# A change to a kernel

A Trainium2 kernel in Tile for eight cores. Each change is traced through the code before it is run; then its result is given, and at the end why.

## The inputs

From the reference program:

~~~python
kernel_name = 'mk_xattn_ffn_d1_seqx_r4_b990bf'
~~~

The reference program's inputs, by name, type and shape, before any split over the cores:

~~~text
x: bfloat16 [4, 512, 512]
ctx_2048: bfloat16 [4, 1024, 512]
L0_xattn_Wq: bfloat16 [512, 512]
L0_xattn_Wg: bfloat16 [512, 512]
L0_xattn_bg: bfloat16 [512]
L0_xattn_Wkv: bfloat16 [1024, 512]
L0_xattn_Wo: bfloat16 [512, 512]
L0_ffn_Wr: bfloat16 [512, 8]
L0_ffn_We: bfloat16 [8, 512, 512]
L0_ffn_be: bfloat16 [8, 512]
~~~

## The kernel

This version passes the check below.

~~~python
import contextlib
from concourse import bass, mybir
from concourse.libnrt import (
    PhysicalAddress,
    get_dma_mask_from_physical,
    logical_to_physical_core_id,
)
BF = mybir.dt.bfloat16
F32 = mybir.dt.float32
AF = mybir.ActivationFunctionType
ALU = mybir.AluOpType
WARM = 20
def input_shard_spec():
    return {
        "x": (("core_a", "core_b"), "hbm", None),
        "ctx_2048": (("core_a", "core_b"), "hbm", None),
        "L0_xattn_Wq": (("core_b", "hbm"), None),
        "L0_xattn_Wg": (("core_b", "hbm"), None),
        "L0_xattn_Wo": (("core_a", "core_b", "hbm"), None),
    }
def kernel(tc, ins, outs):
    ET = mybir.EngineType
    with tc.manual_schedule(engines={ET.PE, ET.Activation, ET.DVE, ET.SP, ET.Pool}):
        _body(tc, ins, outs)
def _body(tc, ins, outs):
    nc = tc.nc
    out = outs[0]
    x, ctx = ins["x"], ins["ctx_2048"]
    Wq, Wg, bg = ins["L0_xattn_Wq"], ins["L0_xattn_Wg"], ins["L0_xattn_bg"]
    Wkv, Wo = ins["L0_xattn_Wkv"], ins["L0_xattn_Wo"]
    Wr, We, be = ins["L0_ffn_Wr"], ins["L0_ffn_We"], ins["L0_ffn_be"]
    groups = [list(range(8))]
    with (
        tc.sbuf_pool(name="const", bufs=1) as cp,
        tc.sbuf_pool(name="work", bufs=2) as wp,
        tc.psum_pool(name="ps", bufs=4) as pp,
        contextlib.ExitStack() as es,
    ):
        def mm_tile(shape, name):
            return pp.tile(shape, F32, tag="mm", bufs=4, name=name)
        def tp_tile(shape, name, dt=BF):
            return pp.tile(shape, dt, tag="tp", bufs=2, name=name)
        ctx_sb = cp.tile([128, 4, 512], BF, name="ctx_sb")
        wkv_sb = cp.tile([128, 8, 512], BF, name="wkv_sb")
        x_sb = cp.tile([128, 2, 512], BF, name="x_sb")
        w2_sb = cp.tile([128, 2, 512], BF, name="w2_sb")
        wo_sb = cp.tile([64, 512], BF, name="wo_sb")
        we_sb = [cp.tile([128, 4, 512], BF, name=f"we_sb{e}") for e in range(8)]
        wr_sb = cp.tile([128, 4, 8], BF, name="wr_sb")
        be_sb = cp.tile([16, 512], BF, name="be_sb")
        bg4 = cp.tile([4, 128], BF, name="bg4")
        def rows(ap):
            return ap.rearrange("(j p) d -> p j d", p=128)
        ctx_r, wkv_r = rows(ctx[0]), rows(Wkv)
        nc.scalar.dma_start(out=ctx_sb[:, 0, :], in_=ctx_r[:, 0, :])
        nc.sync.dma_start(out=wkv_sb[:, 0:2, :], in_=wkv_r[:, 0:2, :])
        nc.sync.dma_start(out=wkv_sb[:, 2:4, :], in_=wkv_r[:, 2:4, :])
        nc.scalar.dma_start(out=ctx_sb[:, 1, :], in_=ctx_r[:, 1, :])
        nc.sync.dma_start(out=wkv_sb[:, 4:6, :], in_=wkv_r[:, 4:6, :])
        nc.sync.dma_start(out=wkv_sb[:, 6:8, :], in_=wkv_r[:, 6:8, :])
        nc.sync.dma_start(out=ctx_sb[:, 2:4, :], in_=ctx_r[:, 2:4, :])
        nc.sync.dma_start(out=w2_sb[:, 0, :], in_=Wq[:, :])
        nc.sync.dma_start(out=w2_sb[:, 1, :], in_=Wg[:, :])
        nc.sync.dma_start(out=wo_sb[:], in_=Wo[:, :])
        nc.sync.dma_start(out=x_sb[:], in_=rows(x[0]))
        nc.sync.dma_start(out=bg4[:], in_=bg.rearrange("(g p) -> g p", p=128))
        nc.sync.dma_start(out=wr_sb[:], in_=rows(Wr))
        def load_expert(e, after=None):
            ld = nc.sync.dma_start(out=we_sb[e][:], in_=rows(We[e]))
            if after is not None:
                tc.add_manual_dep(
                    ld.ins, after.ins.name,
                    mybir.DependencyInfo(mybir.DependencyClass.Sync, mybir.DependencyReason.DATA),
                    reason="the exchange goes first on the DMA engines")
        ident = cp.tile([128, 128], BF, name="ident")
        ones = cp.tile([128, 128], BF, name="ones")
        mhalf = cp.tile([128, 1], F32, name="mhalf")
        nc.vector.memset(ones[:], 1.0)
        nc.vector.memset(mhalf[:], -0.5)
        nc.gpsimd.affine_select(
            out=ident[:], in_=ones[:], compare_op=ALU.is_equal, fill=0.0, base=0,
            pattern=[[-1, 128]], channel_multiplier=1,
        )
        bd = cp.tile([128, 4, 128], BF, name="bd")
        ksc = cp.tile([128, 64], BF, name="ksc")
        nc.vector.memset(bd[:], 0.0)
        nc.vector.memset(ksc[:], 0.0)
        va = [cp.tile([128, 16, 33], BF, name=f"va{s}") for s in range(4)]
        for s in range(4):
            nc.gpsimd.memset(va[s][:, :, 32:33], 1.0)
        zero8 = cp.tile([128, 8], F32, name="zero8")
        nc.vector.memset(zero8[:], 0.0)
        nmean_w = cp.tile([128, 1], BF, name="nmean_w")
        nc.vector.memset(nmean_w[:], -1.0 / 512.0)
        nc.gpsimd.memset(be_sb[:], 0.0)
        nc.sync.dma_start(out=be_sb[0:8, :], in_=be[:, :])
        sel = cp.tile([16, 8, 128], BF, name="sel")
        nc.gpsimd.tensor_copy(out=sel[:], in_=ident[0:16, 8:16].unsqueeze(2).to_broadcast([16, 8, 128]))
        load_expert(0)
        load_expert(1)
        warm = mm_tile([128, 128], "warm")
        for _ in range(WARM):
            nc.tensor.matmul(warm[:], lhsT=ones[:], rhs=ones[:], start=True, stop=True)
        dve_pid = nc.vector.partition_id()
        def evac(eng, dst, src):
            if eng == "v":
                nc.vector.tensor_copy(out=dst, in_=src)
            else:
                nc.scalar.copy(out=dst, in_=src)
        def transpose_pair(w_nat, ot0, wT, col0):
            ps = pp.tile([128, 4, 256], BF, tag="mm", bufs=4, name="w_ps")
            for o in range(2):
                for dt in range(4):
                    nc.tensor.transpose(
                        ps[:, dt, o * 128 : o * 128 + 128], w_nat[:, ot0 + o, dt * 128 : dt * 128 + 128], ident[:])
            evac("v", wT[:, 0:2, col0 : col0 + 256], ps[:, 0:2, :])
            evac("a", wT[:, 2:4, col0 : col0 + 256], ps[:, 2:4, :])
        def transpose_rows(src, dst, eng):
            ps = tp_tile([128, 4, 128], "tp_ps")
            for dt in range(4):
                nc.tensor.transpose(ps[:, dt, :], src[:, dt * 128 : dt * 128 + 128], ident[:])
            evac(eng, dst, ps[:])
        chunks = [(0, 0, 512), (1, 0, 256), (1, 256, 256)]
        wall = cp.tile([128, 8, 772], BF, name="wall")
        kva = cp.tile([128, 8, 132], BF, name="kva")
        allr = [cp.tile([128, 7, n], BF, name=f"allr{c}") for c, (t, f0, n) in enumerate(chunks)]
        cc = es.enter_context(tc.collective(
            replica_groups=groups, shared_outs=[wall[:], kva[:]] + [a[:] for a in allr], sems=2 + len(chunks)))
        wkT = cp.tile([128, 4, 512], BF, name="wkT")
        wvT = cp.tile([128, 4, 512], BF, name="wvT")
        ctxT = [cp.tile([128, 4, 128], BF, name=f"ctxT{s}") for s in range(4)]
        kvpool = tc.psum_pool(name="kvpool", bufs=1)
        kp_ = kvpool.__enter__()
        kvps = kp_.tile([128, 4, 33], F32, name="kvps")
        def k_mm(s):
            kp = mm_tile([128, 512], "kp")
            for dt in range(4):
                nc.tensor.matmul(kp[:], lhsT=ctxT[s][:, dt, :], rhs=wkT[:, dt, :], start=dt == 0, stop=dt == 3)
            return kp
        def k_ev(kp):
            ek = wp.tile([128, 512], BF, name="ek")
            nc.scalar.activation(ek[:], kp[:], AF.Exp)
            rk = wp.tile([128, 512], BF, name="rk")
            nc.vector.tensor_scalar(out=rk[:], in0=ek[:], scalar1=1.0, scalar2=None, op0=ALU.min)
            kf = wp.tile([128, 512], BF, name="kf", bufs=4)
            nc.vector.scalar_tensor_tensor(out=kf[:], in0=kp[:], scalar=0.0, in1=rk[:], op0=ALU.max, op1=ALU.add)
            return kf
        def v_tile(s):
            vp = mm_tile([128, 16, 32], "vp")
            for dt in range(4):
                nc.tensor.matmul(vp[:], lhsT=ctxT[s][:, dt, :], rhs=wvT[:, dt, :], start=dt == 0, stop=dt == 3)
            nc.scalar.copy(out=va[s][:, :, 0:32], in_=vp[:])
        def kv_acc(s, kf):
            for g in range(4):
                for j in range(4):
                    h = 4 * g + j
                    nc.tensor.matmul(
                        kvps[32 * j : 32 * j + 32, g, :], lhsT=kf[:, h * 32 : h * 32 + 32], rhs=va[s][:, h, :],
                        start=(s == 0 and g == 0), stop=(s == 3), skip_group_check=True,
                    )
        def stats(src):
            st = wp.tile([128, 6], F32, name="bn_st")
            nc.vector.bn_stats(out=st[:], in_=src)
            mv = wp.tile([128, 2], F32, name="bn_mv")
            nc.vector.bn_aggr(out=mv[:], in_=st[:])
            return mv
        def rstd(mv):
            ve = wp.tile([128, 1], F32, name="bn_ve")
            nc.gpsimd.tensor_scalar_add(ve[:], mv[:, 1:2], 1e-5)
            rs = wp.tile([128, 1], F32, name="bn_rs")
            nc.gpsimd.tensor_tensor(out=rs[:], in0=ve[:], in1=mhalf[:], op=ALU.pow)
            return rs
        transpose_pair(wkv_sb, 0, wkT, 0)
        transpose_rows(ctx_sb[:, 0, :], ctxT[0][:], "a")
        transpose_pair(wkv_sb, 2, wkT, 256)
        transpose_rows(ctx_sb[:, 1, :], ctxT[1][:], "a")
        transpose_pair(wkv_sb, 4, wvT, 0)
        kp0 = k_mm(0)
        transpose_pair(wkv_sb, 6, wvT, 256)
        w1_sb = cp.tile([128, 512], BF, name="w1_sb")
        nc.vector.tensor_copy(out=w1_sb[:], in_=w2_sb[:, bass.ds(dve_pid // 4, 1), :].rearrange("p o f -> p (o f)"))
        kf0 = k_ev(kp0)
        kp1 = k_mm(1)
        v_tile(0)
        transpose_rows(ctx_sb[:, 2, :], ctxT[2][:], "a")
        wsend = cp.tile([128, 772], BF, name="wsend")
        wps = tp_tile([128, 768], "wps")
        for dt in range(4):
            nc.tensor.transpose(
                wps[:, dt * 128 : dt * 128 + 128],
                w1_sb[:, dt * 128 : dt * 128 + 128], ident[:])
        for dt in range(4):
            nc.tensor.transpose(
                wps[:, 512 + dt * 64 : 576 + dt * 64], wo_sb[:, dt * 128 : dt * 128 + 128], ident[0:64, 0:64])
        wms = tp_tile([128, 4], "wms", F32)
        for dt in range(4):
            nc.tensor.matmul(
                wms[:, dt : dt + 1], lhsT=wo_sb[:, dt * 128 : dt * 128 + 128], rhs=nmean_w[0:64, :], start=True, stop=True)
        nc.vector.tensor_copy(out=wsend[:, 0:768], in_=wps[:])
        nc.vector.tensor_copy(out=wsend[:, 768:772], in_=wms[:])
        inc = cc.remote_dma_broadcast_einops(wall[:], wsend[:], remote_sem=cc.sems[0], repeat="R p f -> S p R f")
        cc.wait_inc(cc.sems[0], inc, acquire=[wall[:]])
        load_expert(2, cc.last_trigger)
        kf1 = k_ev(kp1)
        transpose_rows(ctx_sb[:, 3, :], ctxT[3][:], "v")
        mvs_x = [stats(x_sb[:, t, :]) for t in range(2)]
        rss_x = [rstd(mv) for mv in mvs_x]
        nmx8 = []
        for t in range(2):
            nm = wp.tile([128, 1], F32, name="nmx8")
            nc.vector.tensor_scalar(out=nm[:], in0=mvs_x[t][:, 0:1], scalar1=-0.125, scalar2=None, op0=ALU.mult)
            nmx8.append(nm)
        v_tile(1)
        kp2 = k_mm(2)
        kv_acc(0, kf0)
        xns = []
        for t in range(2):
            xn = wp.tile([128, 512], BF, name="xn")
            nc.vector.tensor_scalar(out=xn[:], in0=x_sb[:, t, :], scalar1=mvs_x[t][:, 0:1], scalar2=rss_x[t][:], op0=ALU.subtract, op1=ALU.mult)
            xns.append(xn)
        kf2 = k_ev(kp2)
        kp3 = k_mm(3)
        v_tile(2)
        kv_acc(1, kf1)
        kf3 = k_ev(kp3)
        v_tile(3)
        xnT = cp.tile([128, 4, 256], BF, name="xnT")
        transpose_rows(xns[0][:], xnT[:, :, 0:128], "a")
        kv_acc(2, kf2)
        transpose_rows(xns[1][:], xnT[:, :, 128:256], "v")
        kv_acc(3, kf3)
        kvc = cp.tile([128, 4, 33], BF, name="kvc")
        nc.vector.tensor_copy(out=kvc[:], in_=kvps[:])
        kvpool.__exit__(None, None, None)
        inc = cc.remote_dma_broadcast_einops(
            kva[:], kvc[:].rearrange("p g e -> p (g e)"), remote_sem=cc.sems[1], repeat="R p f -> S p R f")
        cc.wait_inc(cc.sems[1], inc, acquire=[kva[:]])
        load_expert(3, cc.last_trigger)
        for e in range(4, 8):
            load_expert(e)
        bgT = cp.tile([128, 4], F32, name="bgT")
        bps = tp_tile([128, 4], "bps")
        nc.tensor.transpose(bps[:], bg4[:], ident[0:4, 0:4])
        nc.scalar.mul(bgT[:], bps[:], 0.5)
        qf = cp.tile([128, 4, 256], BF, name="qf")
        th = cp.tile([128, 4, 256], BF, name="th")
        def q_proj(g2):
            qp = mm_tile([128, 2, 256], "qp")
            for gg in range(2):
                g = g2 * 2 + gg
                for dt in range(4):
                    nc.tensor.matmul(qp[:, gg, :], lhsT=wall[:, g, dt * 128 : dt * 128 + 128], rhs=xnT[:, dt, :], start=dt == 0, stop=dt == 3)
            return qp
        def q_exp(qp):
            eq = wp.tile([128, 2, 256], BF, name="eq")
            nc.scalar.activation(eq[:], qp[:], AF.Exp)
            return eq
        def q_phi(g2, qp, eq):
            rq = wp.tile([128, 2, 256], BF, name="rq")
            nc.vector.tensor_scalar(out=rq[:], in0=eq[:], scalar1=1.0, scalar2=None, op0=ALU.min)
            nc.vector.scalar_tensor_tensor(out=qf[:, 2 * g2 : 2 * g2 + 2, :], in0=qp[:], scalar=0.0, in1=rq[:], op0=ALU.max, op1=ALU.add)
        def g_proj(g2):
            gp = mm_tile([128, 2, 256], "gp")
            for gg in range(2):
                g = g2 * 2 + gg
                for dt in range(4):
                    nc.tensor.matmul(gp[:, gg, :], lhsT=wall[:, 4 + g, dt * 128 : dt * 128 + 128], rhs=xnT[:, dt, :], start=dt == 0, stop=dt == 3)
            for gg in range(2):
                g = g2 * 2 + gg
                nc.scalar.activation(th[:, g, :], gp[:, gg, :], AF.Tanh, bias=bgT[:, g : g + 1], scale=0.5)
        qp0 = q_proj(0)
        qp1 = q_proj(1)
        eq0, eq1 = q_exp(qp0), q_exp(qp1)
        q_phi(0, qp0, eq0)
        g_proj(0)
        kvs = cp.tile([128, 4, 33], BF, name="kvs")
        pair = (dve_pid // 2) * 2
        nc.vector.tensor_tensor(
            out=kvs[:].rearrange("p g e -> p (g e)"), in0=kva[:, bass.ds(pair, 1), :].rearrange("p o f -> p (o f)"),
            in1=kva[:, bass.ds(pair + 1, 1), :].rearrange("p o f -> p (o f)"), op=ALU.add)
        for j in range(4):
            p = slice(32 * j, 32 * j + 32)
            nc.vector.tensor_copy(
                out=ksc[p, j : j + 61 : 20], in_=kvs[p, :, 32:33].rearrange("p g o -> p (g o)"))
        q_phi(1, qp1, eq1)
        for j in range(4):
            p = slice(32 * j, 32 * j + 32)
            evac("v" if j < 2 else "a", bd[p, :, 32 * j : 32 * j + 32], kvs[p, :, 0:32])
        g_proj(1)
        oppool = tc.psum_pool(name="oppool", bufs=1)
        op_ = oppool.__enter__()
        ops = [op_.tile([128, 512], F32, name=f"op{t}") for t in range(2)]
        agT = [cp.tile([128, 4, 128], BF, name=f"agT{t}") for t in range(2)]
        dn = tp_tile([128, 2, 16], "dn", F32)
        for t in range(2):
            for g in range(4):
                nc.tensor.matmul(dn[:, t, :], lhsT=qf[:, g, t * 128 : t * 128 + 128], rhs=ksc[:, g * 16 : g * 16 + 16], start=g == 0, stop=g == 3)
        de = wp.tile([128, 32], F32, name="de")
        nc.vector.tensor_scalar(out=de[:], in0=dn[:].rearrange("p t h -> p (t h)"), scalar1=1e-6, scalar2=2.0, op0=ALU.add, op1=ALU.mult)
        zr = wp.tile([128, 32], BF, name="zr")
        with nc.allow_low_precision("z is a matmul operand"):
            nc.vector.reciprocal(out=zr[:], in_=de[:])
        zx = [wp.tile([128, 512], BF, name=f"zx{t}") for t in range(2)]
        for t in range(2):
            nc.scalar.copy(
                out=zx[t][:].rearrange("p (h e) -> p h e", e=32),
                in_=zr[:, t * 16 : t * 16 + 16].unsqueeze(2).to_broadcast([128, 16, 32]))
        tgs = []
        def att_num(t):
            ts = slice(t * 128, t * 128 + 128)
            num = mm_tile([128, 4, 128], "num")
            for g in range(4):
                nc.tensor.matmul(num[:, g, :], lhsT=bd[:, g, :], rhs=qf[:, g, ts], start=True, stop=True)
            tg = wp.tile([128, 4, 128], F32, name="tg")
            nc.vector.scalar_tensor_tensor(out=tg[:], in0=th[:, :, ts], scalar=1.0, in1=num[:], op0=ALU.add, op1=ALU.mult)
            tgs.append(tg)
        def att_z(t):
            nc.tensor.matmul(ops[t][:], lhsT=ident[:], rhs=x_sb[:, t, :], start=True, stop=False, skip_group_check=True)
            zb = mm_tile([128, 4, 128], "zb")
            for g in range(4):
                nc.tensor.matmul(zb[:, g, :], lhsT=zx[t][:, g * 128 : g * 128 + 128], rhs=ident[:], start=True, stop=True)
            nc.vector.tensor_tensor(out=agT[t][:], in0=tgs[t][:], in1=zb[:], op=ALU.mult)
        att_num(0)
        att_num(1)
        att_z(0)
        att_z(1)
        mvs, rss, hls, x2Ts, loTs, lgs = {}, {}, {}, {}, {}, {}
        def o_proj(t):
            op = ops[t][:]
            for g in range(4):
                nc.tensor.matmul(
                    op.rearrange("p (r o) -> p r o", o=64), lhsT=agT[t][:, g, :],
                    rhs=wall[:, :, 512 + g * 64 : 576 + g * 64], start=False, stop=g == 3, skip_group_check=True)
        nmeans = {}
        def mean(t):
            mm = tp_tile([128, 8], "mm8", F32)
            for g in range(4):
                nc.tensor.matmul(mm[:], lhsT=agT[t][:, g, :], rhs=wall[:, :, 768 + g], start=g == 0, stop=g == 3)
            nmean = wp.tile([128, 1], F32, name="nmean")
            junk = wp.tile([128, 8], F32, name="junk8")
            nc.vector.scalar_tensor_tensor(
                out=junk[:], in0=mm[:], scalar=nmx8[t][:], in1=zero8[:], op0=ALU.add, op1=ALU.add, accum_out=nmean[:])
            nmeans[t] = nmean
        def ln2_hi(t):
            hi = wp.tile([128, 512], BF, name="hi")
            nc.scalar.activation(hi[:], ops[t][:], AF.Identity, bias=nmeans[t][:], scale=1.0)
            hls[t] = hi
        def ln2_stats(t):
            mvs[t] = stats(ops[t][:])
            rss[t] = rstd(mvs[t])
        def ln2_lo(t):
            lo = wp.tile([128, 512], BF, name="lo")
            nc.vector.scalar_tensor_tensor(
                out=lo[:], in0=ops[t][:], scalar=mvs[t][:, 0:1], in1=hls[t][:], op0=ALU.subtract, op1=ALU.subtract)
            return lo
        def x2_tr(t, src, dst, eng):
            d = wp.tile([128, 4, 128], BF, name=dst)
            transpose_rows(src[:], d[:], eng)
            return d
        def logits(t):
            lg = tp_tile([128, 8], "lg", F32)
            for dt in range(4):
                nc.tensor.matmul(lg[:], lhsT=x2Ts[t][:, dt, :], rhs=wr_sb[:, dt, :], start=dt == 0, stop=False)
            for dt in range(4):
                nc.tensor.matmul(lg[:], lhsT=loTs[t][:, dt, :], rhs=wr_sb[:, dt, :], start=False, stop=dt == 3)
            lgs[t] = lg
        gts, gbs = {}, {}
        def router(t):
            lg, rs = lgs[t], rss[t]
            ls = wp.tile([128, 8], F32, name="ls")
            nc.vector.tensor_scalar(out=ls[:], in0=lg[:], scalar1=rs[:], scalar2=None, op0=ALU.mult)
            m8 = wp.tile([128, 8], F32, name="m8")
            nc.vector.max(out=m8[:], in_=ls[:])
            nm = wp.tile([128, 1], F32, name="nm")
            nc.vector.tensor_scalar(out=nm[:], in0=m8[:, 0:1], scalar1=-1.0, scalar2=None, op0=ALU.mult)
            ex = wp.tile([128, 8], F32, name="ex")
            nc.scalar.activation(ex[:], ls[:], AF.Exp, bias=nm[:], scale=1.0)
            yield
            nc.vector.memset(m8[:, 2:8], 3.0e38)
            mr = wp.tile([128, 8], F32, name="mr")
            nc.vector.match_replace(out=mr[:], in_to_replace=m8[:], in_values=ls[:], imm_value=-3.0e38)
            ge = wp.tile([128, 8], F32, name="ge")
            sm = wp.tile([128, 1], F32, name="sm")
            nc.vector.scalar_tensor_tensor(out=ge[:], in0=mr[:], scalar=-2.9e38, in1=ex[:], op0=ALU.is_lt, op1=ALU.mult, accum_out=sm[:])
            yield
            rsm = wp.tile([128, 1], F32, name="rsm")
            nc.vector.reciprocal(out=rsm[:], in_=sm[:])
            g16 = wp.tile([128, 16], BF, name="g16")
            gt = wp.tile([128, 8], F32, name="gt")
            if t == 0:
                nc.vector.tensor_scalar(out=gt[:], in0=ge[:], scalar1=rsm[:], scalar2=rs[:], op0=ALU.mult, op1=ALU.mult)
            nc.vector.tensor_scalar(out=g16[:, 0:8], in0=ge[:], scalar1=rsm[:], scalar2=None, op0=ALU.mult)
            nc.vector.tensor_scalar(out=g16[:, 8:16], in0=ge[:], scalar1=rsm[:], scalar2=rs[:], op0=ALU.mult, op1=ALU.mult)
            gts[t], gbs[t] = gt, g16
            yield
        def gates_tr(t):
            gtp = tp_tile([16, 128], "gtp")
            nc.tensor.transpose(gtp[:], gbs[t][:], ident[:])
            gT = wp.tile([16, 128], BF, name="gT")
            nc.scalar.copy(out=gT[:], in_=gtp[:])
            gTs[t] = gT
        def bias_acc(t):
            nc.tensor.matmul(ops[t][:], lhsT=gTs[t][:], rhs=be_sb[:], start=False, stop=False, skip_group_check=True)
        gTs, gbcs, gxs = {}, [cp.tile([128, 8, 128], BF, name=f"gbc{t}") for t in range(2)], {}
        def spread(t, h):
            gp = tp_tile([128, 4, 128], "gbp", F32)
            for e in range(4):
                nc.tensor.matmul(gp[:, e, :], lhsT=sel[:, 4 * h + e, :], rhs=gTs[t][:], start=True, stop=True)
            nc.scalar.copy(out=gbcs[t][:, 4 * h : 4 * h + 4, :], in_=gp[:])
        def scale_in(t, e):
            gx = wp.tile([128, 4, 128], BF, name="gx", bufs=12)
            nc.vector.tensor_tensor(
                out=gx[:], in0=x2Ts[t][:], in1=gbcs[t][:, e, :].unsqueeze(1).to_broadcast([128, 4, 128]), op=ALU.mult)
            gxs[t, e] = gx
        def acc_mm(t, e, f0=0, n=512):
            for dt in range(4):
                nc.tensor.matmul(
                    ops[t][:, f0 : f0 + n], lhsT=gxs[t, e][:, dt, :], rhs=we_sb[e][:, dt, f0 : f0 + n],
                    start=False, stop=(e == 7 and dt == 3), skip_group_check=True)
        res = [cp.tile([128, n], BF, name=f"res{c}") for c, (t, f0, n) in enumerate(chunks)]
        chain = []
        def exp_mm(e):
            ep = mm_tile([128, 512], "ep")
            for dt in range(4):
                nc.tensor.matmul(ep[:], lhsT=x2Ts[0][:, dt, :], rhs=we_sb[e][:, dt, :], start=dt == 0, stop=dt == 3)
            return ep
        def exp_evac(e, ep):
            acc = wp.tile([128, 512], F32, name="acc", bufs=3)
            if e == 0:
                nc.vector.tensor_scalar(out=acc[:], in0=ep[:], scalar1=gts[0][:, 0:1], scalar2=None, op0=ALU.mult)
            else:
                nc.vector.scalar_tensor_tensor(
                    out=acc[:], in0=ep[:], scalar=gts[0][:, e : e + 1], in1=chain[-1][:], op0=ALU.mult, op1=ALU.add)
            chain.append(acc)
        mean(0)
        o_proj(0)
        ln2_hi(0)
        mean(1)
        o_proj(1)
        ln2_hi(1)
        ln2_stats(0)
        x2Ts[0] = x2_tr(0, hls[0], "x2T", "v")
        lo0 = ln2_lo(0)
        ep0 = exp_mm(0)
        ln2_stats(1)
        lo1 = ln2_lo(1)
        loTs[0] = x2_tr(0, lo0, "loT", "a")
        x2Ts[1] = x2_tr(1, hls[1], "x2T", "a")
        ep1 = exp_mm(1)
        logits(0)
        r0, r1 = router(0), router(1)
        for _ in range(3):
            next(r0)
        loTs[1] = x2_tr(1, lo1, "loT", "a")
        ep2 = exp_mm(2)
        logits(1)
        exp_evac(0, ep0)
        ep3 = exp_mm(3)
        gates_tr(0)
        next(r1)
        bias_acc(0)
        spread(0, 1)
        exp_evac(1, ep1)
        next(r1)
        ep4 = exp_mm(4)
        scale_in(0, 5)
        next(r1)
        scale_in(0, 6)
        scale_in(0, 7)
        exp_evac(2, ep2)
        exp_evac(3, ep3)
        exp_evac(4, ep4)
        acc_mm(0, 5)
        gates_tr(1)
        acc_mm(0, 6)
        bias_acc(1)
        spread(1, 0)
        spread(1, 1)
        acc_mm(0, 7)
        acc1 = wp.tile([128, 256], F32, name="acc1")
        nc.scalar.copy(out=acc1[:], in_=ops[1][:, 256:512])
        for e in range(4):
            scale_in(1, e)
        nc.vector.tensor_tensor(out=res[0][:], in0=ops[0][:], in1=chain[-1][:], op=ALU.add)
        for e in range(4, 8):
            scale_in(1, e)
        for e in range(8):
            acc_mm(1, e, 0, 256)
        nc.vector.tensor_copy(out=res[1][:], in_=ops[1][:, 0:256])
        ep = mm_tile([128, 256], "epl")
        for e in range(8):
            for dt in range(4):
                nc.tensor.matmul(
                    ep[:], lhsT=gxs[1, e][:, dt, :], rhs=we_sb[e][:, dt, 256:512],
                    start=(e == 0 and dt == 0), stop=(e == 7 and dt == 3))
        nc.vector.tensor_tensor(out=res[2][:], in0=ep[:], in1=acc1[:], op=ALU.add)
        for arm in tc.SwitchCoreId([mybir.EngineType.Pool], n=512):
            rank = arm.logical % 8
            root = logical_to_physical_core_id(arm.logical - rank, arm.node_id_4, trn_type="TRN2")
            pa = PhysicalAddress.from_phys(root, node_id=arm.node_id_4)
            if rank:
                mask = get_dma_mask_from_physical(arm.pa.phys, root)
                for c in range(len(chunks)):
                    cc.remote_dma(allr[c][:, rank - 1, :], res[c][:], remote_sem=cc.sems[2 + c],
                                  pid=pa.pnc, routing_id=pa.rid, dma_engine_mask=mask)
            else:
                cc.wait_entry_barrier(synchronizes=[a[:] for a in allr])
                masks = [
                    get_dma_mask_from_physical(
                        logical_to_physical_core_id(arm.logical + r, arm.node_id_4, trn_type="TRN2"), root)
                    for r in range(1, 8)
                ]
                tot = sum(bin(m).count("1") for m in masks)
                for c in range(len(chunks)):
                    cc.wait_inc(cc.sems[2 + c], tot, acquire=[allr[c][:]])
        es.close()
        o_r = out.rearrange("b (h t p) f -> p (b h) t f", h=2, t=2, p=128)
        pid = nc.partition_id()
        with tc.If(pid == 0):
            for c, (t, f0, n) in enumerate(chunks):
                nc.sync.dma_start(out=o_r[:, 0, t, f0 : f0 + n], in_=res[c][:])
                nc.sync.dma_start(out=o_r[:, 1:8, t, f0 : f0 + n], in_=allr[c][:])
        oppool.__exit__(None, None, None)
~~~

## The check

Each version is built for the chip and then run in the instruction-level simulator with its race detector on. The run must end, and the outputs must be finite and agree with the reference within bounds. A version can fail by a data race, a semaphore race, a deadlock, NaN or inf, wrong values, a read of memory that it has not written, or a refusal by the build. The simulator fills memory that was never written with NaN and refuses most reads of bytes that still belong to an earlier tile. Tile gives a tile its slot at its first write; tiles of one tag take their slots in the order in which the code first writes them, while other ready work may be reordered; a deadlock over slots is found when the kernel is built.

## Change 1, to the kernel above

~~~diff
--- before.py
+++ after.py
@@ -10,6 +10,7 @@
 AF = mybir.ActivationFunctionType
 ALU = mybir.AluOpType
 WARM = 20
+EPS2_HI = 134.0 * 2.0**-26
 def input_shard_spec():
     return {
         "x": (("core_a", "core_b"), "hbm", None),
@@ -92,6 +93,11 @@
         nc.vector.memset(zero8[:], 0.0)
         nmean_w = cp.tile([128, 1], BF, name="nmean_w")
         nc.vector.memset(nmean_w[:], -1.0 / 512.0)
+        eps_parts = []
+        for v in (EPS2_HI, 2e-6 - EPS2_HI):
+            ep_ = cp.tile([1, 32], BF, name="eps_part")
+            nc.vector.memset(ep_[:], v)
+            eps_parts.append(ep_)
         nc.gpsimd.memset(be_sb[:], 0.0)
         nc.sync.dma_start(out=be_sb[0:8, :], in_=be[:, :])
         sel = cp.tile([16, 8, 128], BF, name="sel")
@@ -120,7 +126,7 @@
             for dt in range(4):
                 nc.tensor.transpose(ps[:, dt, :], src[:, dt * 128 : dt * 128 + 128], ident[:])
             evac(eng, dst, ps[:])
-        chunks = [(0, 0, 512), (1, 0, 256), (1, 256, 256)]
+        chunks = [(0, 0, 512), (1, 0, 256), (1, 256, 128), (1, 384, 128)]
         wall = cp.tile([128, 8, 772], BF, name="wall")
         kva = cp.tile([128, 8, 132], BF, name="kva")
         allr = [cp.tile([128, 7, n], BF, name=f"allr{c}") for c, (t, f0, n) in enumerate(chunks)]
@@ -183,6 +189,9 @@
         kp1 = k_mm(1)
         v_tile(0)
         transpose_rows(ctx_sb[:, 2, :], ctxT[2][:], "a")
+        kf1 = k_ev(kp1)
+        transpose_rows(ctx_sb[:, 3, :], ctxT[3][:], "v")
+        v_tile(1)
         wsend = cp.tile([128, 772], BF, name="wsend")
         wps = tp_tile([128, 768], "wps")
         for dt in range(4):
@@ -201,8 +210,6 @@
         inc = cc.remote_dma_broadcast_einops(wall[:], wsend[:], remote_sem=cc.sems[0], repeat="R p f -> S p R f")
         cc.wait_inc(cc.sems[0], inc, acquire=[wall[:]])
         load_expert(2, cc.last_trigger)
-        kf1 = k_ev(kp1)
-        transpose_rows(ctx_sb[:, 3, :], ctxT[3][:], "v")
         mvs_x = [stats(x_sb[:, t, :]) for t in range(2)]
         rss_x = [rstd(mv) for mv in mvs_x]
         nmx8 = []
@@ -210,7 +217,6 @@
             nm = wp.tile([128, 1], F32, name="nmx8")
             nc.vector.tensor_scalar(out=nm[:], in0=mvs_x[t][:, 0:1], scalar1=-0.125, scalar2=None, op0=ALU.mult)
             nmx8.append(nm)
-        v_tile(1)
         kp2 = k_mm(2)
         kv_acc(0, kf0)
         xns = []
@@ -221,13 +227,13 @@
         kf2 = k_ev(kp2)
         kp3 = k_mm(3)
         v_tile(2)
+        xnT = cp.tile([128, 4, 256], BF, name="xnT")
+        transpose_rows(xns[0][:], xnT[:, :, 0:128], "a")
         kv_acc(1, kf1)
         kf3 = k_ev(kp3)
         v_tile(3)
-        xnT = cp.tile([128, 4, 256], BF, name="xnT")
-        transpose_rows(xns[0][:], xnT[:, :, 0:128], "a")
+        transpose_rows(xns[1][:], xnT[:, :, 128:256], "a")
         kv_acc(2, kf2)
-        transpose_rows(xns[1][:], xnT[:, :, 128:256], "v")
         kv_acc(3, kf3)
         kvc = cp.tile([128, 4, 33], BF, name="kvc")
         nc.vector.tensor_copy(out=kvc[:], in_=kvps[:])
@@ -259,19 +265,23 @@
             rq = wp.tile([128, 2, 256], BF, name="rq")
             nc.vector.tensor_scalar(out=rq[:], in0=eq[:], scalar1=1.0, scalar2=None, op0=ALU.min)
             nc.vector.scalar_tensor_tensor(out=qf[:, 2 * g2 : 2 * g2 + 2, :], in0=qp[:], scalar=0.0, in1=rq[:], op0=ALU.max, op1=ALU.add)
-        def g_proj(g2):
-            gp = mm_tile([128, 2, 256], "gp")
-            for gg in range(2):
-                g = g2 * 2 + gg
+        def g_mm(g2, ggs, gp=None):
+            gp = gp or mm_tile([128, 2, 256], "gp")
+            for gg in ggs:
                 for dt in range(4):
-                    nc.tensor.matmul(gp[:, gg, :], lhsT=wall[:, 4 + g, dt * 128 : dt * 128 + 128], rhs=xnT[:, dt, :], start=dt == 0, stop=dt == 3)
+                    nc.tensor.matmul(
+                        gp[:, gg, :], lhsT=wall[:, 4 + g2 * 2 + gg, dt * 128 : dt * 128 + 128], rhs=xnT[:, dt, :],
+                        start=dt == 0, stop=dt == 3)
+            return gp
+        def g_tanh(g2, gp):
             for gg in range(2):
                 g = g2 * 2 + gg
                 nc.scalar.activation(th[:, g, :], gp[:, gg, :], AF.Tanh, bias=bgT[:, g : g + 1], scale=0.5)
+        def g_proj(g2):
+            g_tanh(g2, g_mm(g2, [0, 1]))
         qp0 = q_proj(0)
         qp1 = q_proj(1)
         eq0, eq1 = q_exp(qp0), q_exp(qp1)
-        q_phi(0, qp0, eq0)
         g_proj(0)
         kvs = cp.tile([128, 4, 33], BF, name="kvs")
         pair = (dve_pid // 2) * 2
@@ -280,29 +290,32 @@
             in1=kva[:, bass.ds(pair + 1, 1), :].rearrange("p o f -> p (o f)"), op=ALU.add)
         for j in range(4):
             p = slice(32 * j, 32 * j + 32)
-            nc.vector.tensor_copy(
-                out=ksc[p, j : j + 61 : 20], in_=kvs[p, :, 32:33].rearrange("p g o -> p (g o)"))
+            nc.vector.tensor_scalar(
+                out=ksc[p, j : j + 61 : 20], in0=kvs[p, :, 32:33].rearrange("p g o -> p (g o)"),
+                scalar1=2.0, scalar2=None, op0=ALU.mult)
+        q_phi(0, qp0, eq0)
         q_phi(1, qp1, eq1)
         for j in range(4):
             p = slice(32 * j, 32 * j + 32)
             evac("v" if j < 2 else "a", bd[p, :, 32 * j : 32 * j + 32], kvs[p, :, 0:32])
-        g_proj(1)
+        gp1 = g_mm(1, [0])
         oppool = tc.psum_pool(name="oppool", bufs=1)
         op_ = oppool.__enter__()
         ops = [op_.tile([128, 512], F32, name=f"op{t}") for t in range(2)]
         agT = [cp.tile([128, 4, 128], BF, name=f"agT{t}") for t in range(2)]
         dn = tp_tile([128, 2, 16], "dn", F32)
         for t in range(2):
+            for i, ep_ in enumerate(eps_parts):
+                nc.tensor.matmul(dn[:, t, :], lhsT=ones[0:1, :], rhs=ep_[:, 0:16], start=i == 0, stop=False)
             for g in range(4):
-                nc.tensor.matmul(dn[:, t, :], lhsT=qf[:, g, t * 128 : t * 128 + 128], rhs=ksc[:, g * 16 : g * 16 + 16], start=g == 0, stop=g == 3)
-        de = wp.tile([128, 32], F32, name="de")
-        nc.vector.tensor_scalar(out=de[:], in0=dn[:].rearrange("p t h -> p (t h)"), scalar1=1e-6, scalar2=2.0, op0=ALU.add, op1=ALU.mult)
+                nc.tensor.matmul(dn[:, t, :], lhsT=qf[:, g, t * 128 : t * 128 + 128], rhs=ksc[:, g * 16 : g * 16 + 16], start=False, stop=g == 3)
         zr = wp.tile([128, 32], BF, name="zr")
         with nc.allow_low_precision("z is a matmul operand"):
-            nc.vector.reciprocal(out=zr[:], in_=de[:])
+            nc.vector.reciprocal(out=zr[:], in_=dn[:].rearrange("p t h -> p (t h)"))
+        g_tanh(1, g_mm(1, [1], gp1))
         zx = [wp.tile([128, 512], BF, name=f"zx{t}") for t in range(2)]
         for t in range(2):
-            nc.scalar.copy(
+            (nc.vector.tensor_copy, nc.scalar.copy)[t](
                 out=zx[t][:].rearrange("p (h e) -> p h e", e=32),
                 in_=zr[:, t * 16 : t * 16 + 16].unsqueeze(2).to_broadcast([128, 16, 32]))
         tgs = []
@@ -321,13 +334,13 @@
                 nc.tensor.matmul(zb[:, g, :], lhsT=zx[t][:, g * 128 : g * 128 + 128], rhs=ident[:], start=True, stop=True)
             nc.vector.tensor_tensor(out=agT[t][:], in0=tgs[t][:], in1=zb[:], op=ALU.mult)
         att_num(0)
+        att_z(0)
         att_num(1)
-        att_z(0)
         att_z(1)
         mvs, rss, hls, x2Ts, loTs, lgs = {}, {}, {}, {}, {}, {}
-        def o_proj(t):
+        def o_proj(t, gs=range(4)):
             op = ops[t][:]
-            for g in range(4):
+            for g in gs:
                 nc.tensor.matmul(
                     op.rearrange("p (r o) -> p r o", o=64), lhsT=agT[t][:, g, :],
                     rhs=wall[:, :, 512 + g * 64 : 576 + g * 64], start=False, stop=g == 3, skip_group_check=True)
@@ -367,18 +380,16 @@
         gts, gbs = {}, {}
         def router(t):
             lg, rs = lgs[t], rss[t]
-            ls = wp.tile([128, 8], F32, name="ls")
-            nc.vector.tensor_scalar(out=ls[:], in0=lg[:], scalar1=rs[:], scalar2=None, op0=ALU.mult)
             m8 = wp.tile([128, 8], F32, name="m8")
-            nc.vector.max(out=m8[:], in_=ls[:])
+            nc.vector.max(out=m8[:], in_=lg[:])
             nm = wp.tile([128, 1], F32, name="nm")
-            nc.vector.tensor_scalar(out=nm[:], in0=m8[:, 0:1], scalar1=-1.0, scalar2=None, op0=ALU.mult)
+            nc.vector.tensor_scalar(out=nm[:], in0=m8[:, 0:1], scalar1=rs[:], scalar2=-1.0, op0=ALU.mult, op1=ALU.mult)
             ex = wp.tile([128, 8], F32, name="ex")
-            nc.scalar.activation(ex[:], ls[:], AF.Exp, bias=nm[:], scale=1.0)
+            nc.scalar.activation(ex[:], lg[:], AF.Exp, bias=nm[:], scale=rs[:])
             yield
             nc.vector.memset(m8[:, 2:8], 3.0e38)
             mr = wp.tile([128, 8], F32, name="mr")
-            nc.vector.match_replace(out=mr[:], in_to_replace=m8[:], in_values=ls[:], imm_value=-3.0e38)
+            nc.vector.match_replace(out=mr[:], in_to_replace=m8[:], in_values=lg[:], imm_value=-3.0e38)
             ge = wp.tile([128, 8], F32, name="ge")
             sm = wp.tile([128, 1], F32, name="sm")
             nc.vector.scalar_tensor_tensor(out=ge[:], in0=mr[:], scalar=-2.9e38, in1=ex[:], op0=ALU.is_lt, op1=ALU.mult, accum_out=sm[:])
@@ -436,10 +447,11 @@
         o_proj(0)
         ln2_hi(0)
         mean(1)
-        o_proj(1)
+        o_proj(1, [0, 1])
+        x2Ts[0] = x2_tr(0, hls[0], "x2T", "a")
+        o_proj(1, [2, 3])
         ln2_hi(1)
         ln2_stats(0)
-        x2Ts[0] = x2_tr(0, hls[0], "x2T", "v")
         lo0 = ln2_lo(0)
         ep0 = exp_mm(0)
         ln2_stats(1)
@@ -448,10 +460,10 @@
         x2Ts[1] = x2_tr(1, hls[1], "x2T", "a")
         ep1 = exp_mm(1)
         logits(0)
+        loTs[1] = x2_tr(1, lo1, "loT", "a")
         r0, r1 = router(0), router(1)
         for _ in range(3):
             next(r0)
-        loTs[1] = x2_tr(1, lo1, "loT", "a")
         ep2 = exp_mm(2)
         logits(1)
         exp_evac(0, ep0)
@@ -487,13 +499,15 @@
         for e in range(8):
             acc_mm(1, e, 0, 256)
         nc.vector.tensor_copy(out=res[1][:], in_=ops[1][:, 0:256])
-        ep = mm_tile([128, 256], "epl")
-        for e in range(8):
-            for dt in range(4):
-                nc.tensor.matmul(
-                    ep[:], lhsT=gxs[1, e][:, dt, :], rhs=we_sb[e][:, dt, 256:512],
-                    start=(e == 0 and dt == 0), stop=(e == 7 and dt == 3))
-        nc.vector.tensor_tensor(out=res[2][:], in0=ep[:], in1=acc1[:], op=ALU.add)
+        for c in range(2, len(chunks)):
+            _, f0, n = chunks[c]
+            ep = mm_tile([128, n], "epl")
+            for e in range(8):
+                for dt in range(4):
+                    nc.tensor.matmul(
+                        ep[:], lhsT=gxs[1, e][:, dt, :], rhs=we_sb[e][:, dt, f0 : f0 + n],
+                        start=(e == 0 and dt == 0), stop=(e == 7 and dt == 3))
+            nc.vector.tensor_tensor(out=res[c][:], in0=ep[:], in1=acc1[:, f0 - 256 : f0 - 256 + n], op=ALU.add)
         for arm in tc.SwitchCoreId([mybir.EngineType.Pool], n=512):
             rank = arm.logical % 8
             root = logical_to_physical_core_id(arm.logical - rank, arm.node_id_4, trn_type="TRN2")
~~~

### Trace

1. The hunks, in the diff's order.
- `EPS2_HI` is a Python constant, 134·2^-26.
- `eps_parts`: a loop of two trips, each taking a `[1, 32]` BF tile from `cp` (`bufs=1`) with `name="eps_part"` and writing it by a DVE memset.
- `chunks`: four entries instead of three, which changes `allr`, `res`, the `sems` count and the sends.
- `k_ev(kp1)`, the transposes of `ctx_sb[:, 3]` and `v_tile(1)` move ahead of `wsend`; tags `mm`, `tp`, `ek`, `rk`, `kf`.
- The `xns` transposes move, the second now on ACT.
- `g_proj` splits into `g_mm` and `g_tanh`; `q_phi(0)` moves after the `ksc` writes; `ksc` gains a factor 2.
- `dn` takes two K=1 matmuls per t from `eps_parts`; `de` goes, and `reciprocal` reads PSUM.
- `zx[0]` moves to DVE; `att_z(0)` comes before `att_num(1)`.
- `o_proj` takes a list of groups; the router drops `ls`; `loTs[1]` moves earlier.
- The tail loops over chunks 2 and 3.

2. `EPS2_HI` is 67·2^-25, and 67 needs seven significant bits, so BF holds it exactly. Its value is about 1.9968e-6. The remainder, about 3.2e-9, is rounded only relatively. The sum is 2e-6, which is twice the former 1e-6.

3. The `eps_parts` slots. The loop runs `cp.tile([1, 32], BF, name="eps_part")` twice, with both variable and name unchanged. The pool is `tc.sbuf_pool(name="const", bufs=1)`, and no `bufs=` is given on the call. Do the two tiles share one tag? The code names every other looped `cp` tile apart, for example `f"we_sb{e}"`, `f"va{s}"`, `f"ctxT{s}"`, `f"agT{t}"`. Without `bufs=` on the call, tiles of one tag share the pool's `bufs` slots, and the default tag is the same for both trips whether it follows the name or the variable. So the tag has one slot for two tiles.

4. By hand. Trip 0: v = 134·2^-26, and the memset is the first write of tile A, which takes the only slot. Trip 1: v = 2e-6 − `EPS2_HI`, and the memset is the first write of tile B, which needs that slot. B may have it only after A's release, and a release depends on all accessors of A. A stays in `eps_parts[0]`. Who reads A? `nc.tensor.matmul(dn[:, t, :], lhsT=ones[0:1, :], rhs=ep_[:, 0:16], start=i == 0, stop=False)`, at t=0, i=0 and again at t=1, i=0.

5. Could A's reads all finish without B? The PE order in the code is: t=0 A, t=0 B, four `qf` matmuls, t=1 A, t=1 B, four `qf` matmuls. The matmul on B at t=0 needs B's memset; B's memset needs A released; A's release needs the t=1 matmul on A, which comes after the B matmul on PE. `manual_schedule` lists PE, so its matmuls are issued in the written order and the last cannot pass the first. That closes a cycle: memset B, t=1 matmul on A, t=0 matmul on B, memset B.

6. A second cycle exists without that order. Memset B stands early on DVE, before `evac("v", wT[:, 0:2, ...])` and the `kvs` add. The matmuls on A stand after PE work that needs those results: `wkT` feeds `k_mm`. `manual_schedule` lists DVE too, so while memset B waits for its slot nothing behind it on DVE runs. The body runs under `manual_schedule` with all five engines, so the written order is kept. Even if the memset were let slip back, step 5 holds.

7. Could B simply overwrite A's bytes, giving wrong values or a refused read? Slots are tracked and B's first write waits for A's release, so the wait comes first. The failure is a slot deadlock, found at the build.

8. The remaining places. `chunks` tails: `allr` widths 512, 256, 128, 128 sum to 1024 as before, and so do `res`. `sems=2 + len(chunks)` gives 6, and the index `2 + c` reaches 5. `acc1[:, f0 - 256 : f0 - 256 + n]` gives 0:128 and 128:256. The output slices by `f0` cover 0:512 for t=1. This closes.

9. PSUM: tag `mm` four banks, tag `tp` two, `kvps` one before `ops` takes two: at most eight. `epl` twice uses `mm` slots, whose earlier holders `ep0` to `ep4` were read by `exp_evac`. `gp1` keeps its bank across `dn`, and `g_tanh` reads it before the `zb` tile of t=1 needs to reuse it. At `num`, the oldest slot is `qp0`'s, read by `q_exp` and `q_phi(0)`, both issued. This closes.

10. `dn`: t=0 and t=1 lie in one bank. The start at t=1 clears the bits of the bank, but the t=0 group has ended by then and its data stay. `start=False` on the `qf` matmuls then adds onto the eps sums. `ones[0:1]` and `ep_` both start at partition 0 with K=1. `ksc` zeros stay zero. The result, 2·den + 2e-6, equals the former `de`.

11. Early `k_ev(kp1)`: `kf` has four buffers. `ek` and `rk` have two each, and their readers follow at once. `v_tile(1)` reads `ctxT[1]` and `wvT`, both written earlier. This closes.

12. Router: `nc.vector.max`, `match_replace` and the activation read `lg` in PSUM. `match_replace` has `m8` in SBUF, so there is one PSUM tensor. `rs` is positive, so the top two are unchanged. `lg` of t=0 and the early `loT` hold two `tp` slots; `lg` of t=1 reuses the second after its `evac` on ACT. This closes.

13. `o_proj(1, [0, 1])` then `[2, 3]`: the `stop` sits at g=3 and every group adds onto the seed by `ident`. `x2_tr(0)` reads `hls[0]` written before. This closes.

14. Weighing: everything besides `eps_part` traces clean. The shared single slot is certain on every schedule, since both tiles are live in the same accumulations at t=0 and t=1. The forecast is a deadlock over slots at the build.

Verdict before the run: it deadlocks (chance of passing: 3 in 100).

### Result

The version deadlocked.

~~~text
concourse.bass_interp.DeadlockException: Deadlock detected!
Tile eps_part_158 (needed by I-159, InstMemset from kernel.py::99) is waiting for a slot of tag 'eps_part' (without tag= or offset=, a tile's tag is its name) of pool 'const' (bufs=1); all of that tag's slots are held by eps_part_156.
If the tiles on a line above must be live at the same time, raise bufs= for their tag or give some of them another tag.
Core 0, ins I-188, InstTensorLoad from kernel.py::110 deadlocked waiting for instruction I-159, InstMemset from kernel.py::99 to start in instruction I-188
Core 0, ins I-217, InstTensorCopy from kernel.py::113 deadlocked waiting for instruction I-188, InstTensorLoad from kernel.py::110 to start in instruction I-217
Core 0, ins I-218, InstTensorCopy from kernel.py::115 deadlocked waiting for instruction I-217, InstTensorCopy from kernel.py::113 to complete in instruction I-218
Core 0, ins I-224, InstTensorCopy from kernel.py::115 deadlocked waiting for instruction I-218, InstTensorCopy from kernel.py::115 to start in instruction I-224
Core 0, ins I-234, InstTensorCopy from kernel.py::113 deadlocked waiting for instruction I-217, InstTensorCopy from kernel.py::113 to start in instruction I-234
Core 0, ins I-235, InstTensorCopy from kernel.py::115 deadlocked waiting for instruction I-234, InstTensorCopy from kernel.py::113 to complete in instruction I-235
Core 0, ins I-235, InstTensorCopy from kernel.py::115 deadlocked waiting for instruction I-224, InstTensorCopy from kernel.py::115 to start in instruction I-235
Core 0, ins I-251, InstTensorCopy from kernel.py::113 deadlocked waiting for instruction I-234, InstTensorCopy from kernel.py::113 to start in instruction I-251
Core 0, ins I-252, InstTensorCopy from kernel.py::115 deadlocked waiting for instruction I-251, Inst
~~~

## Trying a fix

Steps 3 to 5 found it: eps_part_158, due from the memset I-159 at kernel.py::99, waits for the one slot that eps_part_156 holds. The second part needs its own tag. A distinct name supplies it without touching pool const; no other looped cp tile repeats a name.

~~~diff
--- before.py
+++ after.py
@@ -96,5 +96,5 @@
         eps_parts = []
         for v in (EPS2_HI, 2e-6 - EPS2_HI):
-            ep_ = cp.tile([1, 32], BF, name="eps_part")
+            ep_ = cp.tile([1, 32], BF, name=f"eps_part{len(eps_parts)}")
             nc.vector.memset(ep_[:], v)
             eps_parts.append(ep_)
~~~

The names become eps_part0 and eps_part1, so each memset takes its own slot and neither waits for the dn matmuls. The cost is one more tile of 64 bytes per partition. A fault further on could have been hidden: the reordered tp and mm tiles, the PSUM reads in the router, or the fourth chunk. Their slots and counts close on recounting, so a pass is likely. Chance of passing: 92 in 100.

The patched version passed the check.

The run confirms that the shared name was the fault and that nothing hidden behind it fails the check; the patched version was not run on a chip. The patch cures the fault for the check: each part has its own slot, no order is added, and the whole change stays, at the price of one small tile in `const`. No hunk of the change was tested alone. The message also names another mend, a higher `bufs=` for the tag, which was not run.

## Why change 1 failed

A tile without `tag=` or `offset=` takes its name as its tag, as the message states, and tiles of one tag with no `bufs=` on the call share the pool's `bufs` slots. With one slot, a second tile's first write waits for the release of the first, which depends on all its readers. Before the change the epsilon was the immediate `scalar1=1e-6` of the `de` instruction, and the looped `cp` tiles all had distinct names.

On a chip. The build stops while the instructions are being ordered, so no program exists and nothing reaches a chip.

The trace in hindsight. Steps 3 to 6 decide the case and hold: one name, one slot, two live tiles, and an early memset that blocks DVE. The printed part of the message shows the queue behind that memset, on DVE and in the ACT copies that wait for it, and is cut off before any PE line. Step 5's PE cycle follows from the code and appears in no printed line.

Recounted: 67·2^-25 is about 1.9968e-6, leaving about 3.2e-9; 512+256+128+128 is 1024; `sems` is 6 and the highest index 5; four `mm`, two `tp` and two `ops` banks make eight.

Step 3 left open whether the default tag follows the variable or the name; the message settles that it is the name. The patched version keeps the chunk, router and `dn` changes, so its pass bears out steps 8 to 13 together, as far as the check sees them.

To carry over. When a change allocates tiles in a loop and keeps them all for later use, check that each trip gives a distinct name or tag, or that `bufs` of the shared tag covers all the tiles live at once. If neither holds, follow the engine queue from the first write that finds no free slot to the last reader of the tile whose slot it needs.
